# A change to a kernel

A Trainium2 kernel in raw Bass. Each change is traced through the code before it is run; then its result is given, and at the end why.

## The inputs

From the reference program:

~~~python
kernel_name = 'mk_perceiver_d1_seqx_r2_5db698'
~~~

The reference program's inputs, by name, type and shape:

~~~text
x: float32 [8, 128, 512]
ctx_1024: float32 [8, 2048, 512]
mask_BxS2_bk1: bool [8, 2048]
L0_xattn_Wq: float32 [512, 1024]
L0_xattn_Wkv: float32 [512, 2048]
L0_xattn_Wo: float32 [1024, 512]
L0_xattn_bo: float32 [512]
L0_attn_w_cq: float32 [512, 96]
L0_attn_g_qnorm: float32 [96]
L0_attn_w_dq_nope: float32 [96, 512]
L0_attn_w_dq_rope: float32 [96, 1024]
L0_attn_w_ckv: float32 [512, 32]
L0_attn_g_kvnorm: float32 [32]
L0_attn_w_dk_nope: float32 [32, 512]
L0_attn_w_dv: float32 [32, 512]
L0_attn_w_krope: float32 [512, 64]
L0_attn_w_imp: float32 [512, 1]
L0_attn_w_selk: float32 [512, 1536]
L0_attn_w_selv: float32 [512, 512]
L0_attn_w_wink: float32 [512, 1536]
L0_attn_w_winv: float32 [512, 512]
L0_attn_w_gate: float32 [512, 3]
L0_attn_w_proj: float32 [512, 512]
L0_ffn_Wq: float32 [512, 512]
L0_ffn_Wk_c: float32 [512, 128]
L0_ffn_Wv_c: float32 [512, 128]
L0_ffn_Wk: float32 [128, 512]
L0_ffn_Wv: float32 [128, 512]
L0_ffn_Wo: float32 [512, 512]
L0_ffn_W_shared_in: float32 [512, 2048]
L0_ffn_W_shared_out: float32 [1024, 512]
L0_ffn_W1_shared: float32 [512, 2048]
L0_ffn_W2_experts: float32 [8, 1024, 512]
L0_ffn_Wg_gate: float32 [512, 2]
L0_ffn_We_gate: float32 [512, 8]
L0_ffn_group_bias: float32 [2]
L0_ffn_expert_bias: float32 [8]
L0_ffn_norm1_w: float32 [512]
L0_ffn_norm2_w: float32 [512]
~~~

## The kernel

This version passes the check below. Parts that the changes do not touch are left out, as marked.

~~~python
from contextlib import ExitStack
import numpy as np
import concourse.bass as bass
from concourse import mybir
F32 = mybir.dt.float32
F32R = mybir.dt.float32r
I32 = mybir.dt.int32
U8 = mybir.dt.uint8
ALU = mybir.AluOpType
ACT = mybir.ActivationFunctionType
AX = mybir.AxisListType
P = 128
B = 8
D = 512
KC = D // P
TOK = B * P
M = 2048
H = 16
DH = 64
INNER = H * DH
# ... lines 21 to 31 left out
NOPE, ROPE, VH = 32, 64, 32
# ... lines 33 to 64 left out
def flat(ap):
    return ap.rearrange("p k f -> p (k f)")
def stage_queries(nc, x, wq, wkv, ctx_t, ident, q_hi_d, q_lo_d, WKV, C, RAW):
    C_hi, C_lo = C
    with ExitStack() as ctx:
        sb = lambda n, s, d=F32: ctx.enter_context(nc.sbuf_tensor("qa_" + n, s, d))
        sem = lambda n: ctx.enter_context(nc.semaphore("qa_" + n))
        QR = 3
        I = sb("ident", [P, P])
        WQ_hi = sb("wq_hi", [P, KC, INNER], F32R)
        WQ_lo = sb("wq_lo", [P, KC, INNER], F32R)
        X = sb("x", [P, B, D])
        XT_hi = sb("xt_hi", [P, KC, TOK], F32R)
        XT_lo = sb("xt_lo", [P, KC, TOK], F32R)
# ... lines 79 to 87 left out
        vchain, normed, turned, xt_hi, xt_lo = sem("vchain"), sem("normed"), sem("turned"), sem("xt_hi_done"), sem("xt_lo_done")
# ... lines 89 to 105 left out
        def _(sp):
            def load(n):
                if n >= 2:
                    sp.wait_ge(lo_split, n - 1)
                if n < 2:
                    dst = RAW[:, n].rearrange("p k f -> p (k f)").rearrange("p (k f) -> p k f", k=2)
# ... lines 112 to 216 left out
def stage_cross(nc, ctx_t, mask, q_hi_d, q_lo_d, o_t, WKV, C, RAW, wo, OT):
# ... lines 218 to 220 left out
    with ExitStack() as ctx:
        sb = lambda n, s, d=F32: ctx.enter_context(nc.sbuf_tensor(n, s, d))
        sem = lambda n: ctx.enter_context(nc.semaphore(n))
# ... lines 224 to 260 left out
        wo_in = [sem(f"wo_in{j}") for j in range(4)]
        wo_hi, wo_lo, ot_in = sem("wo_hi_done"), sem("wo_lo_done"), sem("ot_in")
        block = ctx.enter_context(nc.Block())
        K, V = "K", "V"
# ... lines 265 to 269 left out
        SL = BS * SLB
# ... lines 271 to 296 left out
        def _(sp):
# ... lines 298 to 324 left out
            def body(i, first, last):
                for s in range(SL):
                    S = i * SL + s
# ... lines 328 to 365 left out
        def _(g):
            for hh in range(2):
                for half in range(2):
                    g.memset(ONES_raw[:, hh, half * DH:(half + 1) * DH], float(hh == half)).then_inc(ones_raw_set, 1)
# ... lines 370 to 380 left out
            def sums(i, s, first):
                hf, blk, GL, kt = place(s)
                S = i * SL + s
                e = E[:, s % 2]
                g.wait_ge(expd, S + 1)
                if blk == 0 and kt == 0:
                    if s >= 0 and (hf or not first):
                        g.wait_ge(es_lo, 4 * i + 2 * hf + GL - 1)
                    g.tensor_tensor(ES[:, GL], e, ZERO[:].broadcast_to([P, 512]), ALU.add).then_inc(summed, 1)
                else:
                    g.wait_ge(summed, S)
                    g.tensor_tensor(ES[:, GL], ES[:, GL], e, ALU.add).then_inc(summed, 1)
            def body(i, first, last):
                for s in range(SL):
                    S = i * SL + s
# ... lines 396 to 421 left out
        def _(a):
            def evac_hi(u, par, kind, n, stacked):
# ... lines 424 to 426 left out
                a.copy(kv_slice(True, kind, n), ps_view(par, kind)).then_inc(kv_hi, 1)
            for u, (kind, n) in enumerate(AHEAD):
                evac_hi(u, u, kind, n, k_landed(0, 0, n - 2) if n >= 2 else None)
            def group_steps(i, s, first):
                s %= SL
                for n in after(s, 3):
                    if n >= 0 or not first:
# ... lines 434 to 437 left out
                        a.copy(ES_hi[:], ES[:, n % 2]).then_inc(es_hi, 1)
                for n in after(s, 4):
                    if n >= 0 or not first:
# ... lines 441 to 445 left out
                        for hh in range(2):
                            a.copy(T1[hh * DH:(hh + 1) * DH], o4[0:DH, :, hh, 1, :]).then_inc(o_copied, 1)
                            a.copy(T2[hh * DH:(hh + 1) * DH], o4[DH:P, :, hh, 0, :]).then_inc(o_copied, 1)
            def exps(i, s, first):
                S = i * SL + s
                a.wait_ge(clipped, S + 1)
                early = first and s < 2
                if not early:
                    a.wait_ge(pv_done, S - 1)
                sc = SC[:, s % 2].rearrange("p (j q) -> p j q", j=GRP)
                a.activation(E2[:, s % 2, :, 0, :], sc, ACT.Exp, scale=DH ** -0.5).then_inc(exp_hi, 1)
                if not early:
                    a.wait_ge(e_lo, S - 1)
                    a.wait_ge(summed, S - 1)
                a.activation(E[:, s % 2], SC[:, s % 2], ACT.Exp, scale=DH ** -0.5).then_inc(expd, 1)
            def body(i, first, last):
                for s in range(SL):
                    S = i * SL + s
# ... lines 464 to 466 left out
                    a.wait_ge(scored, S + 1)
                    a.copy(RIGHT[:], halves[:, :, 1, :]).then_inc(right_out, 1)
                    if s or not first:
                        exps(i, s - 1, first)
                    if has_split(s, last):
# ... lines 472 to 475 left out
                        a.copy(C_hi[:, n % 2, k, :], RAW[:, n % 2, k, :]).then_inc(chi_done, 1)
                    if last and s in WO_AT:
# ... lines 478 to 480 left out
                        a.wait_ge(wo_in[j], 16)
                        a.copy(quarter(WO_hi, j), quarter(WO_raw, j)).then_inc(wo_hi, 1)
# ... lines 483 to 489 left out
        def _(v):
# ... lines 491 to 501 left out
            def group_steps(i, s, first):
# ... lines 503 to 512 left out
                for n in after(s, 6):
                    if n >= 0 or not first:
                        v.wait_ge(totalled, 4 * i + n + 1)
                        v.reciprocal(flat(REC[:]), ps_o[:, 2 * (n % 2), 0:2 * P]).then_inc(rec_done, 1)
# ... lines 517 to 523 left out
            def body(i, first, last):
                for s in range(SL):
                    S = i * SL + s
# ... lines 527 to 529 left out
                    v.wait_ge(right_out, S + 1)
                    v.tensor_tensor(halves[:, :, 0, :], halves[:, :, 0, :], RIGHT[:], ALU.add).then_inc(halves_added, 1)
                    if not (first and s < 2):
                        v.wait_ge(expd, S - 1)
                    v.wait_ge(halves_added, S + 1)
# ... lines 535 to 549 left out
        def _(t):
# ... lines 551 to 562 left out
            def values(s, i, S, first):
                hf, blk, GL, kt = place(s)
                t.wait_ge(e_lo, S + 1)
# ... lines 566 to 588 left out
            def body(i, first, last):
                for s in range(SL):
                    S = i * SL + s
# ... lines 592 to 599 left out
                    if s or not first:
                        t.wait_ge(clipped, S)
# ... lines 602 to 634 left out
def stage_front(nc, x, o_t, x1_d, wts, tables, keep, ROWS, prefetch, WA, RAW, OT):
# ... lines 636 to 638 left out
    XT_hi, XT_lo, S3, GQ, MEAN = keep
    with ExitStack() as ctx:
        sb = lambda n, s, d=F32: ctx.enter_context(nc.sbuf_tensor("t_" + n, s, d))
        I = sb("ident", [P, P])
# ... lines 643 to 651 left out
        bank = lambda n, w=512, rows=P: ps[0:rows, n * 512:n * 512 + w]
        sems = {}
        def done(n):
            if n not in sems:
                sems[n] = ctx.enter_context(nc.semaphore("t_" + n))
# ... lines 657 to 669 left out
        def _(sp):
# ... lines 671 to 681 left out
            for dst, src in pieces:
                sp.dma_start(dst, src).then_inc(const_in, 16)
            for b in range(2, B):
# ... lines 685 to 689 left out
                if b == 2:
                    for dst, src in prefetch:
                        sp.dma_start(dst, src).then_inc(prefetched, 16)
# ... lines 693 to 699 left out
        def _(g):
            g.memset(MEAN, 1.0 / P).then_inc(setup, 1)
            for b in range(B):
                par = b % 2
                if b:
# ... lines 705 to 707 left out
                    g.tensor_tensor(OT_lo[:, par], flat(OT[:, par]), OT_hi[:, par].bitcast(F32), ALU.subtract).then_inc(ot_lo, 1)
# ... lines 709 to 713 left out
        def _(a):
            def split(b):
# ... lines 716 to 718 left out
                a.copy(OT_hi[:, b % 2], flat(OT[:, b % 2])).then_inc(ot_hi, 1)
            split(0)
            split(1)
            for k in STEPS:
                if k + 2 < B:
                    split(k + 2)
                if 0 <= k - 1 < B:
                    b = k - 1
                    a.wait_ge(x_turned, b + 1)
                    a.copy(XT_hi[:, :, b * P:(b + 1) * P], bank(2 + b % 2).rearrange("p (k f) -> p k f", k=KC)).then_inc(xt_hi, 1)
                if k == B - 1:
                    a.wait_ge(prefetched, 16 * len(prefetch))
                    a.wait_ge(xo_done, B)
                    for c0, c1 in PARTS:
                        a.copy(WA[0][:, :, c0:c1], RAW[:, :, c0:c1]).then_inc(round_hi, 1)
        @block.vector
        def _(v):
# ... lines 736 to 738 left out
            v.tensor_tensor(OT_lo[:, 0], flat(OT[:, 0]), OT_hi[:, 0].bitcast(F32), ALU.subtract).then_inc(ot_lo, 1)
# ... lines 740 to 768 left out
        def _(t):
            for k in STEPS:
# ... lines 771 to 791 left out
                if 0 <= k - 2 < B:
                    b = k - 2
                    if b == 0:
                        t.wait_ge(const_in, 16 * NC)
# ... lines 796 to 803 left out
def stage_attend(nc, wts, tables, keep, S, O2, RAW, WA, w_proj, PROJ_RAW):
    w_dqn, w_dqr, w_dkn, w_dv, w_selk, w_selv, w_wink, w_winv = wts
    ident, rope, causal = tables
    XT_hi, XT_lo, S3, GQ, MEAN = keep
    with ExitStack() as ctx:
        sb = lambda n, s, d=F32: ctx.enter_context(nc.sbuf_tensor("a_" + n, s, d))
# ... lines 810 to 815 left out
        I = sb("ident", [P, P])
        ROPE_T = sb("rope", [P, 2, ROPE])
# ... lines 818 to 825 left out
        QT = sb("qt", [QK, 2, G4, P])
        K3T = sb("k3t", [QK, 2, G4, 3, P])
        PT = sb("pt", [P, 12, P])
        NQ = flat(S[:, 0])[:, 0:B * (QL + KVL)].rearrange("p (b f) -> p b f", b=B)
        KR = S[:].rearrange("p n m f -> p (n m f)")[:, TOK:2 * TOK].rearrange("p (n b f) -> p n b f", n=2, b=B)
        R = flat(PT[:]).rearrange("p (a n d) -> p a n d", a=2, n=12)
# ... lines 832 to 834 left out
        bank = lambda n, w=512, rows=P: ps[0:rows, n * 512:n * 512 + w]
        sem = lambda n: ctx.enter_context(nc.semaphore("a_" + n))
        const_in, w_in, dq_in, w_hi_done, w_lo_done, kr_set = (sem(n) for n in
            ("const_in", "w_in", "dq_in", "w_hi_done", "w_lo_done", "kr_set"))
        pw_in, pw_hi, pw_lo = sem("pw_in"), sem("pw_hi_done"), sem("pw_lo_done")
        vchain, hchain = sem("vchain"), sem("hchain")
# ... lines 841 to 843 left out
        ks_copied, kw_copied, vv_copied, q_copied, roped = sem("ks_copied"), sem("kw_copied"), sem("vv_copied"), sem("q_copied"), sem("roped")
# ... lines 845 to 856 left out
        def ring_copy(a, g, u):
            kind, b, n = u
            src = bank(4 + index[u] % 3)
            a.wait_ge(ring_done, len(RING) * g + index[u] + 1)
            if kind == "p":
                if b > 0:
                    a.wait_ge(pv_done, B * g + b)
                a.copy(flat(PT[:, 4 * n:4 * n + 4]), src).then_inc(ring_copied, 1)
            else:
                dst = QT[:, b % 2] if n == Q_ else K3T[:, b % 2, :, n, :]
                a.copy(dst, src[0:QK].rearrange("p (h f) -> p h f", h=G4)).then_inc(ring_copied, 1)
# ... lines 868 to 871 left out
        def _(sp):
            def load_w(g):
                for dst, src in round_weights((w_selk, w_wink, w_selv, w_winv), RAW, g):
                    sp.dma_start(dst, src).then_inc(w_in, 16)
# ... lines 876 to 881 left out
            for dst, src in ((I[:], ident), (ROPE_T[:], rope), (CAUSAL[:], causal)):
                sp.dma_start(dst, src).then_inc(const_in, 16)
# ... lines 884 to 896 left out
        def _(g_):
            g_.wait_ge(kr_done, 2)
            for b in range(B):
                g_.tensor_copy(T4[:, b, K1_, :, NOPE:], KRT[:, b:b + 1, :].broadcast_to([P, G4, ROPE])).then_inc(kr_set, 1)
            def body(g, first, last):
                each = lambda t: t.unsqueeze(2).broadcast_to([P, 12, P])
                for k in range(B + 2):
                    if k >= 2:
                        b = k - 2
                        g_.wait_ge(rec_done, B * g + b + 1)
                        g_.tensor_tensor(S[:, b % 3], S[:, b % 3], each(rec[:, b % 2]), ALU.mult).then_inc(s_scaled, 1)
                    if k < B:
                        g_.wait_ge(s_maxed, B * g + k + 1)
                        g_.tensor_tensor(S[:, k % 3], S[:, k % 3], each(mx[:, k % 2]), ALU.subtract).then_inc(s_shifted, 1)
            rounds(body)
        @block.scalar
        def _(a):
            def split(n):
                a.wait_ge(w_in, 64 * n)
                for c0, c1 in PARTS:
                    a.copy(W_hi[:, :, c0:c1], RAW[:, :, c0:c1]).then_inc(w_hi_done, 1)
            def copy_keys(g, b):
                a.wait_ge(ks_done, B * g + b + 1)
                a.copy(T4[:, b, KS_].rearrange("p h d -> p (h d)"), bank(b % 2, GK)).then_inc(ks_copied, 1)
                a.wait_ge(kw_done, B * g + b + 1)
                a.copy(T4[:, b, KW_].rearrange("p h d -> p (h d)"), bank(2 + b % 2, GK)).then_inc(kw_copied, 1)
# ... lines 923 to 925 left out
            def copy_ranks():
                for n, (dst, w, turned) in enumerate(((NQT, QL, nq_turned), (CKT, KVL, ck_turned))):
                    a.wait_ge(turned, 1)
                    a.copy(dst, ps[0:w, (6 - 2 * n) * 512:(8 - 2 * n) * 512]).then_inc(nqt_copied, 1)
            def body(g, first, last):
# ... lines 931 to 934 left out
                for b in range(B):
# ... lines 936 to 943 left out
                    for n, at in ((1, 0), (2, GV), (0, 3 * GV)):
                        a.copy(V3[:, b, n], heads(vb[:, at:at + GV], G4)).then_inc(vv_copied, 1)
                    a.copy(T4[:, b, K1_, :, 0:NOPE], heads(vb[:, 2 * GV:3 * GV], G4)).then_inc(vv_copied, 1)
                if last:
                    a.wait_ge(pw_in, 16)
                    a.copy(PW_hi, PROJ_RAW).then_inc(pw_hi, 1)
                else:
                    split(g + 1)
                for k in STEPS:
# ... lines 953 to 955 left out
                    if 1 <= k <= B:
                        b = k - 1
                        a.wait_ge(s_shifted, B * g + b + 1)
                        a.activation(flat(S[:, b % 3]), flat(S[:, b % 3]), ACT.Exp, scale=QK ** -0.5).then_inc(s_expd, 1)
# ... lines 960 to 963 left out
        def _(v):
# ... lines 965 to 969 left out
            v.wait_ge(const_in, 48)
            h = Chain(v, hchain, 0, 0)
            def normalise_ranks():
# ... lines 973 to 979 left out
                for r, s_ in enumerate((slice(0, QL), slice(QL, QL + KVL))):
                    w = s_.stop - s_.start
                    h.link(v.tensor_tensor(NQ[:, :, s_], S3[:, :, s_], ms[:, 1, r * B:(r + 1) * B].unsqueeze(2).broadcast_to([P, B, w]), ALU.mult))
                    v.tensor_tensor(NQ[:, :, s_], NQ[:, :, s_], GQ[:, s_].unsqueeze(1).broadcast_to([P, B, w]), ALU.mult).then_inc(nq_done, 1)
            def shared_keys_and_gates():
# ... lines 985 to 987 left out
                v.tensor_tensor(gs[:, 0], means, ms[:, 0, 0:B].unsqueeze(2).broadcast_to([P, B, 3]), ALU.subtract).then_inc(gate_shifted, 1)
# ... lines 989 to 996 left out
            def gates():
# ... lines 998 to 1000 left out
                v.tensor_tensor(GATE[:], gs[:, 1], ms[:, 0, B:2 * B].unsqueeze(2).broadcast_to([P, B, 3]), ALU.mult).then_inc(gate_set, 1)
# ... lines 1002 to 1007 left out
            def body(g, first, last):
                c = Chain(v, vchain, g, 3 * B)
                link = c.link
                for b in range(B):
# ... lines 1012 to 1020 left out
                    v.tensor_tensor(R[:, 0], x_, ROPE_T[:, 0:1, :].broadcast_to([P, 12, ROPE]), ALU.mult)
                    link(v.tensor_tensor(R[:, 1], x_, ROPE_T[:, 1:2, :].broadcast_to([P, 12, ROPE]), ALU.mult))
                    v.tensor_tensor(x_[:, :, 0:H_], R[:, 0, :, 0:H_], R[:, 1, :, H_:], ALU.add)
                    v.tensor_tensor(x_[:, :, H_:], R[:, 0, :, H_:], R[:, 1, :, 0:H_], ALU.add).then_inc(roped, 1)
# ... lines 1025 to 1029 left out
                for k in STEPS:
                    if 0 <= k - 2 < B:
                        b = k - 2
                        v.wait_ge(s_expd, B * g + b + 1)
                        link(v.tensor_reduce(rec[:, b % 2], S[:, b % 3], AX.X, ALU.add))
                        link(v.reciprocal(rec[:, b % 2], rec[:, b % 2]))
                        r4 = rec[:, b % 2].rearrange("p (h i) -> p h i", i=3)
                        v.tensor_tensor(r4, r4, GATE[:, b:b + 1, :].broadcast_to([P, 4, 3]), ALU.mult).then_inc(rec_done, 1)
                    if k < B:
                        b = k
                        v.wait_ge(s_done, B * g + b + 1)
                        v.tensor_tensor(S[:, b % 3].rearrange("p (a i) f -> p a (i f)", a=4),
                                        ps[:, 0:4 * 512].rearrange("p (a f) -> p a f", a=4)[:, :, 0:3 * P],
                                        flat(CAUSAL[:]).unsqueeze(1).broadcast_to([P, 4, 3 * P]), ALU.add).then_inc(s_read, 1)
                        v.wait_ge(s_read, B * g + b + 1)
                        v.tensor_reduce(mx[:, b % 2], S[:, b % 3], AX.X, ALU.max).then_inc(s_maxed, 1)
# ... lines 1046 to 1052 left out
        def _(t):
            def dense(out, b, w0, w1):
                n = 0
                for k in range(KC):
                    for x_, w in ((XT_lo, W_hi), (XT_hi, W_lo), (XT_hi, W_hi)):
# ... lines 1058 to 1069 left out
            def turn_ranks():
                t.wait_ge(const_in, 48)
# ... lines 1072 to 1079 left out
            def body(g, first, last):
# ... lines 1081 to 1106 left out
                t.wait_ge(roped, B * (g + 1))
                if first:
                    t.wait_ge(const_in, 48)
                    t.wait_ge(kr_set, B)
                for k in STEPS:
# ... lines 1112 to 1118 left out
                    if k >= LAGB:
                        b = k - LAGB
                        t.wait_ge(s_scaled, B * g + b + 1)
                        for n in range(3):
                            u = ("p", b, n)
                            ring_free(g, u)
                            for j in range(4):
                                mm = t.transpose(bank(4 + index[u] % 3)[:, j * P:(j + 1) * P], S[:, b % 3, 4 * n + j, :], I[:])
# ... lines 1127 to 1135 left out
                    if k >= LAGB:
# ... lines 1137 to 1140 left out
                        for i in range(3):
                            for j in range(G4):
                                mm = t.matmul(bank(7, P)[j * VH:(j + 1) * VH], V3[:, b, i, j, :], PT[:, 3 * j + i, :],
# ... lines 1144 to 1157 left out
def stage_project(nc, x1_d, x2_d, ident, ROWS, XT_hi, XT_lo, WA, compress, WC, wq, WQ_raw):
    with ExitStack() as ctx:
        sb = lambda n, s, d=F32: ctx.enter_context(nc.sbuf_tensor("p_" + n, s, d))
        I = sb("ident", [P, P])
        W_hi, W_lo = (flat(w[:])[:, 0:KC * D].rearrange("p (k f) -> p k f", k=KC) for w in WA)
        WC_raw, WC_hi, WC_lo = WC
        OT_hi = sb("ot_hi", [P, 4, D], F32R)
        OT_lo = sb("ot_lo", [P, 4, D], F32R)
        X1 = sb("x1", [P, B, D])
        X2 = sb("x2", [P, 4, D])
# ... lines 1168 to 1170 left out
        ps = ctx.enter_context(nc.psum_tensor("p_ps", [P, 8 * 512], F32))
        bank = lambda n: ps[:, n * 512:(n + 1) * 512]
        sem = lambda n: ctx.enter_context(nc.semaphore("p_" + n))
        ident_in, wc_in, wq_in, wc_hi_done, wc_lo_done, vchain = (sem(n) for n in ("ident_in", "wc_in", "wq_in", "wc_hi_done", "wc_lo_done", "vchain"))
# ... lines 1175 to 1178 left out
        block = ctx.enter_context(nc.Block())
# ... lines 1180 to 1197 left out
        def _(g):
            g.wait_ge(wc_hi_done, 1)
            g.tensor_tensor(flat(WC_lo[:]), flat(WC_raw[:]), flat(WC_hi[:]).bitcast(F32), ALU.subtract).then_inc(wc_lo_done, 1)
        @block.scalar
        def _(a):
            for k in STEPS:
                if k == HB:
                    a.wait_ge(wc_in, 32)
                    a.copy(flat(WC_hi[:]), flat(WC_raw[:])).then_inc(wc_hi_done, 1)
                for b in pair(k):
                    if b >= 4:
                        a.wait_ge(y_done, b - 3)
                    a.copy(OT_hi[:, b % 4], ROWS[:, b]).then_inc(ot_hi, 1)
                for b in pair(k - 2):
                    a.wait_ge(x_turned, b + 1)
                    a.copy(XT_hi[:, :, b * P:(b + 1) * P], bank(6 + b % 2).rearrange("p (k f) -> p k f", k=KC)).then_inc(xt_hi, 1)
        @block.vector
        def _(v):
            c = Chain(v, vchain, 0, 0)
            for k in STEPS:
# ... lines 1218 to 1235 left out
                for b in pair(k - 2):
                    v.wait_ge(xt_hi, b + 1)
                    s_ = slice(b * P, (b + 1) * P)
                    v.tensor_tensor(XT_lo[:, :, s_], bank(6 + b % 2).rearrange("p (k f) -> p k f", k=KC), XT_hi[:, :, s_].bitcast(F32),
# ... lines 1240 to 1264 left out
HF = D // H
DC = D // 4
HID = 1024
META_W = 16
GROUPS_E, EPG = 2, 4
# ... lines 1270 to 1276 left out
def stage_ffn_attend(nc, wts, tables, ROWS, XT_hi, XT_lo, LG, prefetch, WC, RAW, W4):
    _, _, _, wk, wv, wo, wg, we, g_bias, e_bias, norm1 = wts
    ident, rope_t = tables
    with ExitStack() as ctx:
        sb = lambda n, s, d=F32: ctx.enter_context(nc.sbuf_tensor("g_" + n, s, d))
        HALF = 512
        NL = GROUPS_E + E_ALL
        I = sb("ident", [P, P])
        ROPE_T = sb("rope", [P, 2, P])
        BIAS = sb("bias", [P, NL])
        N1 = sb("n1", [P, D])
        WG = sb("wg", [P, KC, NL])
# ... lines 1289 to 1304 stand in the diff
        OT_lo = sb("ot_lo", [P, D], F32R)
        stats = sb("stats", [P, 6])
        mom = sb("mom", [P, B, 2])
        rs = sb("rs", [P, 4, 4])
        LT = sb("lt", [NL, TOK])
# ... lines 1310 to 1324 stand in the diff
        STEPS = range(B + 4)
        NORMS = {B: range(0, 4), B + 1: range(4, 6), B + 2: range(6, 8)}
        TURNS = {k + 1: bs for k, bs in NORMS.items()}
        at = lambda k: 0 <= k < B
        VALUES = {0: range(0, 4), 1: range(4, 8)}
        NC = 7
# ... lines 1331 to 1337 stand in the diff
                      (N1[:], norm1.partition_broadcast(P)), (WG[:, :, 0:GROUPS_E], rows(wg)), (WG[:, :, GROUPS_E:], rows(we)))
            assert len(pieces) == NC
            for dst, src in pieces:
                sp.dma_start(dst, src).then_inc(const_in, 16)
            for dst, src in prefetch:
# ... lines 1343 to 1359 stand in the diff
                w_ = S[b % 3]
                g.wait_ge(s_expd, H * (b + 1))
                if b:
                    g.wait_ge(summed, b)
                g.tensor_tensor(SS[:], w_[:, :, 0:P // 2], w_[:, :, P // 2:], ALU.add).then_inc(halved, 1)
                g.wait_ge(halved, 2 * b + 1)
                g.tensor_tensor(SS[:, :, 0:P // 4], SS[:, :, 0:P // 4], SS[:, :, P // 4:], ALU.add).then_inc(halved, 1)
                g.wait_ge(rec_done, b + 1)
                g.tensor_tensor(w_, w_, sm[:, b % 2].unsqueeze(2).broadcast_to([P, H, P]), ALU.mult).then_inc(scaled, 1)
        @block.scalar
        def _(a):
            a.copy(flat(WQ_hi[:]), flat(RAW[:])).then_inc(wq_hi_done, 1)
            for n in range(4):
                a.wait_ge(c_done, n + 1)
# ... lines 1374 to 1381 stand in the diff
                    b = k - 2
                    for n in range(4):
                        a.wait_ge(p_turned, 4 * b + n + 1)
                        if b:
                            a.wait_ge(pv_done, b)
                        a.copy(flat(PT[:, 4 * n:4 * n + 4]), bank(5 - n % 2)).then_inc(pt_copied, 1)
                if at(k):
                    a.wait_ge(maxed, 2 * k + 2)
                    if k == 1:
                        a.wait_ge(wq_lo_done, 2)
                    if k >= 3:
                        a.wait_ge(p_turned, 4 * (k - 2))
                    for h in range(H):
                        a.activation(S[k % 3][:, h], ps[:, h * P:(h + 1) * P], ACT.Exp, scale=HF ** -0.5,
                                     bias=mx[:, k % 2, h:h + 1]).then_inc(s_expd, 1)
                for b in VALUES.get(k, ()):
                    a.wait_ge(v_done, b + 1)
                    a.copy(V[:, b], bank(4 + b % 4)).then_inc(v_copied, 1)
                if at(k - 2):
# ... lines 1401 to 1404 left out
                    a.copy(OT_hi[:], bank(6)).then_inc(ot_hi, 1)
                for b in TURNS.get(k, ()):
                    a.wait_ge(f_turned, b + 1)
                    a.copy(XT_hi[:, :, b * P:(b + 1) * P], bank(b % 4).rearrange("p (k f) -> p k f", k=KC)).then_inc(xt_hi, 1)
            for t in range(2):
                a.wait_ge(logits_done, t + 1)
                a.copy(LT[:, t * HALF:(t + 1) * HALF], bank(t)[0:NL]).then_inc(lt_copied, 1)
        @block.vector
        def _(v):
            c = Chain(v, vchain, 0, 0)
# ... lines 1415 to 1435 stand in the diff
                    v.tensor_reduce(mx[:, k % 2], ps[:, 0:4 * 512].rearrange("p (h f) -> p h f", f=P), AX.X, ALU.max).then_inc(maxed, 1)
                    v.wait_ge(maxed, 2 * k + 1)
                    v.tensor_scalar(mx[:, k % 2], mx[:, k % 2], -HF ** -0.5, None, ALU.mult).then_inc(maxed, 1)
                if at(k - 1):
                    b = k - 1
                    v.wait_ge(halved, 2 * (b + 1))
                    v.tensor_reduce(sm[:, b % 2], SS[:, :, 0:P // 4], AX.X, ALU.add).then_inc(summed, 1)
                    v.wait_ge(summed, b + 1)
                    v.reciprocal(sm[:, b % 2], sm[:, b % 2]).then_inc(rec_done, 1)
# ... lines 1445 to 1453 left out
                for b in TURNS.get(k, ()):
                    s_ = slice(b * P, (b + 1) * P)
                    v.wait_ge(xt_hi, b + 1)
                    v.tensor_tensor(XT_lo[:, :, s_], bank(b % 4).rearrange("p (k f) -> p k f", k=KC), XT_hi[:, :, s_].bitcast(F32),
# ... lines 1458 to 1469 left out
            v.tensor_tensor(LG[:], bank(2, NL * B).rearrange("p (b n) -> p n b", b=B), BIAS[:].unsqueeze(2).broadcast_to([P, NL, B]),
# ... lines 1471 to 1473 left out
        def _(t_):
            def exact(out, pairs):
                n, steps = 0, 3 * len(pairs)
                for (x_hi, x_lo), (w_hi, w_lo) in pairs:
                    for l, r in ((x_lo, w_hi), (x_hi, w_lo), (x_hi, w_hi)):
                        mm = t_.matmul(out, l, r, start=n == 0, stop=n == steps - 1)
                        n += 1
                return mm
            half = lambda t: slice(t * HALF, (t + 1) * HALF)
            for n in range(4):
                f_ = slice(n // 2 * DC, (n // 2 + 1) * DC)
                exact(bank(n), [((WC_hi[:, k, f_], WC_lo[:, k, f_]), (XT_hi[:, k, half(n % 2)], XT_lo[:, k, half(n % 2)]))
# ... lines 1486 to 1506 stand in the diff
                    mm = t_.transpose(out[:, j * P:(j + 1) * P], src[:, j * P:(j + 1) * P], I[:])
                return mm
            def turn_weights(b, n):
                if n == 0:
                    t_.wait_ge(scaled, b + 1)
                    t_.wait_ge(v_copied, B)
                if 4 * b + n >= 2:
                    t_.wait_ge(pt_copied, 4 * b + n - 1)
                turn(bank(5 - n % 2), flat(S[b % 3][:, 4 * n:4 * n + 4])).then_inc(p_turned, 1)
            for k in STEPS:
                if at(k - 2):
                    turn_weights(k - 2, 0)
                    turn_weights(k - 2, 1)
                if at(k):
                    if k:
                        t_.wait_ge(s_expd, H * k)
                    for h in range(H):
                        q_ = slice(h % 4 * HF, (h % 4 + 1) * HF)
                        mm = t_.matmul(bank(h % 4)[:, h // 4 * P:(h // 4 + 1) * P], QT[q_, h // 4, k * P:(k + 1) * P],
# ... lines 1526 to 1532 stand in the diff
                        t_.matmul(bank(4 + b % 4), CT[:, 1, b * P:(b + 1) * P], WV[:], start=True, stop=True).then_inc(v_done, 1)
                if at(k - 2):
                    b = k - 2
                    turn_weights(b, 2)
                    turn_weights(b, 3)
                    t_.wait_ge(pt_copied, 4 * (b + 1))
                    if b:
                        t_.wait_ge(ot_lo, b)
                    for h in range(H):
                        n = h % 4 * 4 + h // 4
                        q_ = slice(h % 4 * HF, (h % 4 + 1) * HF)
                        mm = t_.matmul(bank(6)[q_, h // 4 * P:(h // 4 + 1) * P], V[:, b, h * HF:(h + 1) * HF], PT[:, n, :],
                                       start=True, stop=True)
                    mm.then_inc(pv_done, 1)
                if at(k - 3):
                    b = k - 3
                    if b == 0:
                        t_.wait_ge(wq_lo_done, 2)
# ... lines 1551 to 1553 left out
                    exact(bank(7), [((OT_hi[:, j * P:(j + 1) * P], OT_lo[:, j * P:(j + 1) * P]), (WQ_hi[:, j], WQ_lo[:, j]))
                                    for j in range(KC)]).then_inc(y_done, 1)
                for b in TURNS.get(k, ()):
                    t_.wait_ge(xf_done, b + 1)
                    if b == 0:
                        t_.wait_ge(s_expd, H * B)
# ... lines 1560 to 1564 left out
            for t in range(2):
                exact(bank(t)[0:NL], [((WG_hi[:, j], WG_lo[:, j]), (XT_hi[:, j, half(t)], XT_lo[:, j, half(t)])) for j in range(KC)]
# ... lines 1567 to 1572 left out
def hidden_piece(w, RAW, j, q):
    dst = RAW[:, q].rearrange("p (s k f) -> p s k f", s=2, k=KC)
    rows = w.rearrange("(k p) n -> p k n", p=P)
    return [(dst[:, s], rows[:, :, s * HID + j * P:s * HID + (j + 1) * P]) for s in range(2)]
def stage_dense(nc, x2_d, xs_d, bs_d, ms_d, wts, order, norm2, ROWS, XT_hi, XT_lo, META, LG, RAW, W_hi, out):
    w_in, w_out, w1, w2 = wts
    with ExitStack() as ctx:
        sb = lambda n, s, d=F32: ctx.enter_context(nc.sbuf_tensor("d_" + n, s, d))
        sem = lambda n: ctx.enter_context(nc.semaphore("d_" + n))
        HK = HID // P
        PW = 2 * D
        TH = TOK // 512
        EH = D // 2
# ... lines 1586 to 1588 left out
        HB_hi, HB_lo = (flat(XT_lo[:])[:, n * HK * P:(n + 1) * HK * P].rearrange("p (k f) -> p k f", k=HK) for n in range(2))
        SG = sb("sg", [P, 2, 512])
        HS = sb("hs", [P, 2, 512])
        N2 = sb("n2", [P, D])
        XS = SG
        X2 = flat(XT_hi[:]).bitcast(F32).rearrange("p (b f) -> p b f", b=B)
# ... lines 1595 to 1598 left out
        BEFORE, TOKEN, EDGE, I = (ORDER[:, a:b] for a, b in ((0, P), (P, P + B), (P + B, P + 2 * B + 1), (P + 2 * B + 1, 2 * P + 2 * B + 1)))
        EARLIER = ORDER[:, 2 * P + 2 * B + 1:].rearrange("p (i j) -> p i j", i=EPG)
        SEL = sb("sel", [P, 1, B])
        RK = flat(HS[:])[:, 0:2 * EPG * EPG * B].rearrange("p (a i j b) -> p a i j b", a=2, i=EPG, j=EPG)
        G = flat(HS[:])[:, 2 * EPG * EPG * B:][:, 0:30 * B].rearrange("p (n b) -> p n b", b=B)
# ... lines 1604 to 1617 left out
        ps = ctx.enter_context(nc.psum_tensor("d_ps", [P, 8 * 512], F32))
        bank = lambda n: ps[:, n * 512:(n + 1) * 512]
# ... lines 1620 to 1623 left out
        n2_in, order_in, vchain = sem("n2_in"), sem("order_in"), sem("vchain")
# ... lines 1625 to 1631 left out
        block = ctx.enter_context(nc.Block())
# ... lines 1633 to 1648 left out
        def _(sp):
            def hidden_group(w, G, j):
                for q in range(GP):
                    sp.wait_ge(w_lo_done, GP * (G - 1) + q + 1)
                    for dst, src in hidden_piece(w, RAW, j + q, q):
                        sp.dma_start(dst, src).then_inc(raw_in[q], 16)
# ... lines 1655 to 1659 left out
            def expert_group(u):
                p, o = UNITS[u]
                for q in range(GP):
                    sp.wait_ge(w_lo_done, GP * (u + 4) + q + 1)
                    dst = RAW[:, q].rearrange("p (k g f) -> p k g f", k=2, g=GROUPS_E)
                    for g in range(GROUPS_E):
                        src = w2[EPG * g + p].rearrange("(k p) n -> p k n", p=P)
                        sp.dma_start(dst[:, :, g, :], src[:, 2 * q:2 * q + 2, o * EH:(o + 1) * EH]).then_inc(raw_in[q], 16)
# ... lines 1668 to 1689 left out
        def _(g):
# ... lines 1691 to 1694 left out
            def split(G, r):
                for q in range(GP):
                    g.wait_ge(raw_in[q], raw_value(G))
                    region_free(g, G, q)
                    g.tensor_tensor(W_hi[:, r, q], RAW[:, q], ZERO[:].broadcast_to([P, PW]), ALU.add).then_inc(w_hi_done, 1)
                    g.wait_ge(w_hi_done, GP * G + q + 1)
                    g.tensor_tensor(W_lo[:, r, q], RAW[:, q], W_hi[:, r, q].bitcast(F32), ALU.subtract).then_inc(w_lo_done, 1)
            def scatter(dst, src, b, sent):
                g.indirect_dma_start(dst, bass.IndirectOffsetOnAxis(ap=POS[:, b:b + 1], axis=0), src, None).then_inc(sent, 16)
# ... lines 1704 to 1735 left out
        def _(a):
            def branch(n0):
                with a.Fori(0, 2) as i:
                    for q in range(GP):
                        for t in range(TH):
# ... lines 1741 to 1744 left out
                            a.copy(HT_hi[:, bass.ds(GP * i + q, 1), t * 512:(t + 1) * 512].rearrange("p o f -> p (o f)"), HS[:, t]).then_inc(h_hi, 1)
            for q in range(GP):
                a.copy(W_hi[:, A_, q], RAW[:, q]).then_inc(w_hi_done, 1)
# ... lines 1748 to 1750 left out
            for j in range(B):
                a.wait_ge(xs_turned, j + 1)
                a.copy(XT_hi[:, :, j * P:(j + 1) * P], bank(j % 2).rearrange("p (k f) -> p k f", k=KC)).then_inc(xs_hi, 1)
# ... lines 1754 to 1757 left out
            a.copy(HB_hi.rearrange("p k (o f) -> p k o f", o=1), HT_hi[:].rearrange("p k (t f) -> p k t f", f=P)[:, :, bass.ds(edge, 1), :]
                   ).then_inc(hb_done, 1)
        @block.vector
        def _(v):
            c = Chain(v, vchain, 0, 0)
            link = c.link
            def route():
                L = lambda a, n=1: LG[:, a:a + n, :]
                each = lambda ap, n: ap.broadcast_to([P, n, B])
# ... lines 1767 to 1786 left out
                pj, pi = (p_.unsqueeze(n).broadcast_to([P, EPG, EPG, B]) for n in (1, 2))
                link(v.tensor_tensor(RK[:, 0], pj, pi, ALU.is_gt))
                link(v.tensor_tensor(RK[:, 1], pj, pi, ALU.is_equal))
                link(v.tensor_tensor(RK[:, 1], RK[:, 1], EARLIER.unsqueeze(3).broadcast_to([P, EPG, EPG, B]), ALU.mult))
# ... lines 1791 to 1847 left out
            for b in range(B):
                v.wait_ge(out_done, b + 1)
                v.tensor_tensor(ROWS[:, b], bank(4 + b % 4), ROWS[:, b], ALU.add).then_inc(added, 1)
                for j in range(2 * b, min(2 * b + 2, B)):
                    v.wait_ge(xs_hi, j + 1)
                    v.tensor_tensor(XT_lo[:, :, j * P:(j + 1) * P], bank(j % 2).rearrange("p (k f) -> p k f", k=KC),
                                    XT_hi[:, :, j * P:(j + 1) * P].bitcast(F32), ALU.subtract).then_inc(xs_lo, 1)
# ... lines 1855 to 1991 left out
def program(nc, x, ctx_t, mask, ident, rope, causal, rope_t, order, wq, wkv, front, attend, w_proj, ffn, dense, norm2, out):
# ... lines 1993 to 2001 left out
    with ExitStack() as ctx:
        sb = lambda n, s, d=F32: ctx.enter_context(nc.sbuf_tensor(n, s, d))
        WA_ = sb("wa", [P, 2, KC, TOK], F32R)
        WA = WA_[:, 0], WA_[:, 1]
        XT_hi = sb("xt_hi", [P, KC, TOK], F32R)
        XT_lo = sb("xt_lo", [P, KC, TOK], F32R)
        RAW = sb("raw", [P, 2, KC, BLK])
        ROUND_RAW = RAW[:].rearrange("p n k f -> p (n k f)").rearrange("p (k f) -> p k f", k=KC)
        WKV = WA, (XT_hi, XT_lo)
        with ExitStack() as late:
            with ExitStack() as inner:
                sb_in = lambda n, s, d=F32: inner.enter_context(nc.sbuf_tensor(n, s, d))
# ... lines 2014 to 2021 left out
            with ExitStack() as inner:
                sb_in = lambda n, s, d=F32: inner.enter_context(nc.sbuf_tensor(n, s, d))
                S = sb_in("s", [P, 3, 12, P])
# ... lines 2025 to 2032 left out
        with ExitStack() as middle:
            sb_in = lambda n, s, d=F32: middle.enter_context(nc.sbuf_tensor(n, s, d))
# ... lines 2035 to 2040 left out
            W4 = [WA_[:, n // 2].rearrange("p k f -> p (k f)")[:, n % 2 * KC * D:(n % 2 + 1) * KC * D].rearrange("p (k f) -> p k f", k=KC) for n in range(4)]
# ... lines 2042 to 2066 left out
    ctx = np.asarray(inputs["ctx_1024"]).reshape(B * M // BLK, BLK, KC, P)
# ... lines 2068 to 2082 left out
~~~

## The check

Each version is built for the chip and then run in the instruction-level simulator with its race detector on. The run must end, and the outputs must be finite and agree with the reference within bounds. A version can fail by a data race, a semaphore race, a deadlock, NaN or inf, wrong values, a read of memory that it has not written, or a refusal by the build. The simulator fills memory that was never written with NaN and refuses most reads of bytes that still belong to an earlier tile.

## Change 1, to the kernel above

~~~diff
--- before.py
+++ after.py
@@ -1289,16 +1289,20 @@
         WG_hi = sb("wg_hi", [P, KC, NL], F32R)
         WG_lo = sb("wg_lo", [P, KC, NL], F32R)
         WC_raw, WC_hi, WC_lo = WC
-        WQ_hi, WQ_lo, WS_hi, WS_lo = W4
-        WK = sb("wk", [P, 2, D])
+        WQ_hi, WQ_lo = W4[0:2]
+        NB = 4
+        WK = sb("wk", [P, D])
         WV = sb("wv", [P, D])
         CT = sb("ct", [P, 2, TOK])
         QT = sb("qt", [P, KC, TOK])
         KT_ = sb("kt", [P, KC, TOK])
         V = sb("v", [P, B, D])
         PT = sb("pt", [P, H, P])
-        R = flat(PT[:]).rearrange("p (r s f) -> p r s f", r=2, s=2)
-        S = (sb("s", [P, H, P])[:], RAW[:].rearrange("p k (h f) -> p (k h) f", f=P), CT[:].rearrange("p a (h f) -> p (a h) f", f=P))
+        R = flat(PT[:]).rearrange("p (n f) -> p n f", n=NB)
+        S0 = sb("s", [P, H, P])
+        PLAIN = flat(S0[:]).rearrange("p (n f) -> p n f", n=NB)
+        SWAPPED = V[:, 0:NB]
+        S = (S0[:], RAW[:].rearrange("p k (h f) -> p (k h) f", f=P), CT[:].rearrange("p a (h f) -> p (a h) f", f=P))
         mx = sb("mx", [P, 2, H])
         sm = sb("sm", [P, 2, H])
         OT_hi = sb("ot_hi", [P, D], F32R)
@@ -1310,15 +1314,16 @@
         SS = flat(WC_raw[:]).rearrange("p (h f) -> p h f", h=H)
         ps = ctx.enter_context(nc.psum_tensor("g_ps", [P, 8 * 512], F32))
         bank = lambda n, w=512: ps[:, n * 512:n * 512 + w]
-        names = """const_in wkv_in wo_in wq_hi_done wq_lo_done swapped k_swapped vchain
-            c_done ct_copied two_done multiplied roped v_done v_copied
+        names = """const_in wkv_in wo_in wq_hi_done wq_lo_done plain_copied turned_by_cos turned_by_sin vchain
+            c_done ct_copied one_done roped v_done v_copied
             s_done maxed s_expd p_turned pt_copied pv_done scaled ot_hi ot_lo y_done y_read xf_done f_turned xt_hi xt_lo
             logits_done lt_copied logits_turned logits_read wg_hi_done wg_lo_done halved summed rec_done prefetched""".split()
         sems = {n: ctx.enter_context(nc.semaphore("g_" + n)) for n in names}
-        (const_in, wkv_in, wo_in, wq_hi_done, wq_lo_done, swapped, k_swapped, vchain,
-         c_done, ct_copied, two_done, multiplied, roped, v_done, v_copied,
+        (const_in, wkv_in, wo_in, wq_hi_done, wq_lo_done, plain_copied, turned_by_cos, turned_by_sin, vchain,
+         c_done, ct_copied, one_done, roped, v_done, v_copied,
          s_done, maxed, s_expd, p_turned, pt_copied, pv_done, scaled, ot_hi, ot_lo, y_done, y_read, xf_done, f_turned, xt_hi,
          xt_lo, logits_done, lt_copied, logits_turned, logits_read, wg_hi_done, wg_lo_done, halved, summed, rec_done, prefetched) = (sems[n] for n in names)
+        swap_in = [ctx.enter_context(nc.semaphore(f"g_swap_in{n}")) for n in range(NB)]
         block = ctx.enter_context(nc.Block())
         UNITS = [(w, c, t) for w in ("q", "k") for c in range(KC) for t in range(2)]
         NU = len(UNITS)
@@ -1331,7 +1336,7 @@
         @block.sync
         def _(sp):
             rows = lambda w: w.rearrange("(k p) n -> p k n", p=P)
-            sp.dma_start(WK[:, 0], wk).then_inc(wkv_in, 16)
+            sp.dma_start(WK[:], wk).then_inc(wkv_in, 16)
             sp.dma_start(WV[:], wv).then_inc(wkv_in, 16)
             pieces = ((I[:], ident), (ROPE_T[:], rope_t),
                       (BIAS[:, 0:GROUPS_E], g_bias.partition_broadcast(P)), (BIAS[:, GROUPS_E:], e_bias.partition_broadcast(P)),
@@ -1343,17 +1348,21 @@
                 sp.dma_start(dst, src).then_inc(prefetched, 16)
             sp.wait_ge(wq_lo_done, 1)
             sp.dma_start(RAW[:], rows(wo)).then_inc(wo_in, 16)
+            for u in range(NU):
+                sp.wait_ge(plain_copied, u + 1)
+                if u >= NB:
+                    sp.wait_ge(roped, u - NB + 1)
+                for n in range(2):
+                    sp.dma_start(SWAPPED[n::2, u % NB, :], PLAIN[1 - n::2, u % NB, :]).then_inc(swap_in[u % NB], 16)
             if prefetch:
                 sp.wait_ge(prefetched, 16 * len(prefetch))
         @block.gpsimd
         def _(g):
-            g.wait_ge(wkv_in, 32)
-            for n in range(2):
-                g.tensor_copy(WK[:, 1, n::2], WK[:, 0, 1 - n::2]).then_inc(k_swapped, 1)
             for u, (w, c, t) in enumerate(UNITS):
-                g.wait_ge(multiplied, 2 * (u + 1))
+                g.wait_ge(turned_by_cos, u + 1)
+                g.wait_ge(turned_by_sin, u + 1)
                 dst = (QT if w == "q" else KT_)[:, c, t * HALF:(t + 1) * HALF]
-                g.tensor_tensor(dst, R[:, u % 2, 0], R[:, u % 2, 1], ALU.add).then_inc(roped, 1)
+                g.tensor_tensor(dst, R[:, u % NB], SWAPPED[:, u % NB], ALU.add).then_inc(roped, 1)
             g.wait_ge(wq_hi_done, 2)
             g.tensor_tensor(flat(WQ_lo[:]), flat(RAW[:]), flat(WQ_hi[:]).bitcast(F32), ALU.subtract).then_inc(wq_lo_done, 1)
             for b in range(B):
@@ -1374,8 +1383,12 @@
                 a.copy(CT[:, n // 2, n % 2 * HALF:(n % 2 + 1) * HALF], bank(n)).then_inc(ct_copied, 1)
             a.wait_ge(const_in, 16 * NC)
             a.copy(flat(WG_hi[:]), flat(WG[:])).then_inc(wg_hi_done, 1)
+            for u in range(NU):
+                a.wait_ge(one_done, u + 1)
+                if u >= NB:
+                    a.wait_ge(swap_in[u % NB], 32 * (u // NB))
+                a.copy(PLAIN[:, u % NB], bank(4 + u % NB)).then_inc(plain_copied, 1)
             a.wait_ge(wo_in, 16)
-            a.wait_ge(two_done, NU)
             a.copy(flat(WQ_hi[:]), flat(RAW[:])).then_inc(wq_hi_done, 1)
             for k in STEPS:
                 if at(k - 2):
@@ -1415,21 +1428,21 @@
             link = c.link
             v.wait_ge(wq_hi_done, 1)
             v.tensor_tensor(flat(WQ_lo[:]), flat(RAW[:]), flat(WQ_hi[:]).bitcast(F32), ALU.subtract).then_inc(wq_lo_done, 1)
-            v.wait_ge(wq_lo_done, 1)
-            for dst, src in ((WS_hi, WQ_hi), (WS_lo, WQ_lo)):
-                for n in range(2):
-                    v.tensor_copy(dst[:, :, n::2], src[:, :, 1 - n::2]).then_inc(swapped, 1)
             v.wait_ge(const_in, 16 * NC)
             v.wait_ge(wg_hi_done, 1)
             v.tensor_tensor(flat(WG_lo[:]), flat(WG[:]), flat(WG_hi[:]).bitcast(F32), ALU.subtract).then_inc(wg_lo_done, 1)
-            for u in range(NU):
-                v.wait_ge(two_done, u + 1)
+            by_table = lambda out, x, s: v.tensor_tensor(out.rearrange("p (b f) -> p b f", f=P), x.rearrange("p (b f) -> p b f", f=P),
+                                                         ROPE_T[:, s:s + 1].broadcast_to([P, HALF // P, P]), ALU.mult)
+            for u in range(NU + 2):
+                if u < NU:
+                    v.wait_ge(one_done, u + 1)
+                    if u >= NB:
+                        v.wait_ge(roped, u - NB + 1)
+                    by_table(R[:, u % NB], bank(4 + u % NB), 0).then_inc(turned_by_cos, 1)
                 if u >= 2:
-                    v.wait_ge(roped, u - 1)
-                for s in range(2):
-                    v.tensor_tensor(R[:, u % 2, s].rearrange("p (b f) -> p b f", f=P),
-                                    bank(4 + 2 * (u % 2) + s).rearrange("p (b f) -> p b f", f=P),
-                                    ROPE_T[:, s:s + 1].broadcast_to([P, HALF // P, P]), ALU.mult).then_inc(multiplied, 1)
+                    n = u - 2
+                    v.wait_ge(swap_in[n % NB], 32 * (n // NB + 1))
+                    by_table(SWAPPED[:, n % NB], SWAPPED[:, n % NB], 1).then_inc(turned_by_sin, 1)
             for k in STEPS:
                 if at(k):
                     v.wait_ge(s_done, k + 1)
@@ -1486,21 +1499,20 @@
                                 for k in range(KC)]).then_inc(c_done, 1)
             for u, (w, c, t) in enumerate(UNITS):
                 if u == 0:
-                    t_.wait_ge(swapped, 4)
+                    t_.wait_ge(wq_lo_done, 1)
                 if w == "k" and c == 0 and t == 0:
-                    t_.wait_ge(k_swapped, 2)
+                    t_.wait_ge(wkv_in, 32)
                     t_.wait_ge(ct_copied, 4)
-                if u >= 2:
-                    t_.wait_ge(multiplied, 2 * (u - 1))
+                if u >= NB:
+                    t_.wait_ge(turned_by_cos, u - NB + 1)
+                    t_.wait_ge(plain_copied, u - NB + 1)
                 f_ = slice(c * P, (c + 1) * P)
-                for s in range(2):
-                    out = bank(4 + 2 * (u % 2) + s)
-                    if w == "q":
-                        hi, lo = ((WQ_hi, WQ_lo), (WS_hi, WS_lo))[s]
-                        mm = exact(out, [((hi[:, k, f_], lo[:, k, f_]), (XT_hi[:, k, half(t)], XT_lo[:, k, half(t)])) for k in range(KC)])
-                    else:
-                        mm = t_.matmul(out, WK[:, s, f_], CT[:, 0, half(t)], start=True, stop=True)
-                mm.then_inc(two_done, 1)
+                out = bank(4 + u % NB)
+                if w == "q":
+                    mm = exact(out, [((WQ_hi[:, k, f_], WQ_lo[:, k, f_]), (XT_hi[:, k, half(t)], XT_lo[:, k, half(t)])) for k in range(KC)])
+                else:
+                    mm = t_.matmul(out, WK[:, f_], CT[:, 0, half(t)], start=True, stop=True)
+                mm.then_inc(one_done, 1)
             t_.wait_ge(roped, NU)
             def turn(out, src):
                 for j in range(KC):
@@ -1526,7 +1538,8 @@
                                        KT_[q_, h // 4, k * P:(k + 1) * P], start=True, stop=True)
                     mm.then_inc(s_done, 1)
                 if k in VALUES:
-                    t_.wait_ge(multiplied, 2 * NU)
+                    t_.wait_ge(turned_by_cos, NU)
+                    t_.wait_ge(plain_copied, NU)
                     for b in VALUES[k]:
                         if b >= 4:
                             t_.wait_ge(v_copied, b - 3)
~~~

### Trace

1. Hunks in order.
 - Buffers: `WQ_hi, WQ_lo = W4[0:2]`; `WK` shrinks to `[P, D]`. `R` becomes four 512-wide slots in `PT`, `PLAIN` four slots in `S0`, and `SWAPPED` is `V[:, 0:NB]`.
 - Semaphores: `swapped`, `k_swapped`, `two_done`, `multiplied` go. `plain_copied`, `turned_by_cos`, `turned_by_sin`, `one_done` and four `swap_in` come.
 - Sync: direct `WK` load; two partition-swapping DMAs per unit.
 - GpSimd: weight swap removed; adds `R` and `SWAPPED`.
 - Scalar: copies banks 4..7 to `PLAIN`; the `two_done` wait goes.
 - Vector: cosine product from PSUM, then sine product in `SWAPPED` two units later.
 - Tensor: one output per unit in `bank(4 + u % NB)`; new waits, also before the value matmuls.

2. Shapes and sizes. `PT` and `S0` hold 16*128 = 2048 words per partition, so four slots of 512 fit. `V[:, 0:4]` is also [128, 4, 512]. `HALF` is 512, one full PSUM bank. `UNITS` has 2*4*2 = 16 entries. `WK` shrinks, so space does not grow. Net semaphores rise by four; the 256 on the core, of which some are reserved, are not threatened by this stage's printed list.

3. Is the swap the same function? Before, weight column 2i took column 2i+1 and the reverse, so the second product's output rows were swapped in pairs. Now `SWAPPED[n::2, u % NB, :]` takes `PLAIN[1 - n::2, u % NB, :]`: n=0 sends odd rows to even, n=1 even to odd. Each `c` chunk starts at a multiple of 128, so no pair crosses a chunk. The sine table then multiplies, and GpSimd adds. The partition step sits in dim 0 of the DMA, the dimension from which the Trainium skill's DMA page says the DGE takes partitions. GpSimd's operands `R` and `SWAPPED` are SBUF, as it needs. Values agree.

4. DMA counts. Does a partial count satisfy `swap_in`? Unit 0 adds 16+16 = 32; vector waits `32 * (n // NB + 1)` = 32, the full sum. Unit 4 reuses slot 0: scalar waits `32 * (u // NB)` = 32 before overwriting `PLAIN`, and sync waits `plain_copied` 5 and `roped` 1 before issuing. `roped` 1 follows vector's 32 wait. Hence no increment of unit 4 can help the earlier wait. Unit 15 ends slot 3 at 128, and the last sine wait asks 32*4 = 128.

5. Slot reuse. `R` slot 0 is rewritten by vector at u=4 after `roped` 1, when GpSimd has read it. `SWAPPED` slot 0 is rewritten by DMA after the same value. Vector's in-place sine product is signalled by `turned_by_sin`, which GpSimd awaits with `turned_by_cos`; both operands of its add are therefore complete.

6. Can the ring stop? At vector u=4, `roped` 1 is needed; that needs sine n=0, executed at vector u=2. At u=2 sine needs DMA 0, which needs `plain_copied` 1 only. Tensor u=4 needs both counters at 1. The middle trip u=9 needs `roped` 6, unit 5, whose sine ran at u=7. The tail u=16, 17 issues sines 14 and 15. Every dependency points backwards.

7. Removed waits. `two_done` NU before scalar's second `WQ_hi` copy is replaced by the loop's `one_done` 16. GpSimd's later `WQ_lo` write follows `wq_hi_done` 2, itself after `one_done` 16. Tensor gets `wq_lo_done` 1 at u=0 and `wkv_in` 32 at the first k unit, covering `WK` and `WV`. The second increment of `wq_lo_done` comes long after that first wait, so it cannot meet it.

8. Later owners of borrowed buffers. `V` is copied after `v_done`, whose matmuls follow `t_.wait_ge(roped, NU)`. `S0` is written by the exponentials after `maxed`, which waits on `s_done`, behind `roped` 16 as well. `PT` is filled at k=2. All readers of the borrowed slots precede `roped` 16. The value banks 4..7 additionally wait on `turned_by_cos` and `plain_copied`.

9. Who reads a result bank, and in what order? Scalar runs `a.wait_ge(one_done, u + 1)` and `a.copy(PLAIN[:, u % NB], bank(4 + u % NB))`. Vector runs `v.wait_ge(one_done, u + 1)` and `by_table(R[:, u % NB], bank(4 + u % NB), 0)`. At u=0 both are released by the same value 1 and both read all 512 columns and 128 partitions of bank 4. Vector does not await `plain_copied`; scalar does not await `turned_by_cos`. For u >= 4 the extra waits are `swap_in` of unit u-4 for scalar and `roped` u-3 for vector, neither of which orders the two reads of unit u.

10. Does read against read matter? The Trainium skill's PSUM page says that two different engines on one bank and quadrant collide, reads with reads included, and that the hardware raises an error and returns wrong data instead of arbitrating. The next tensor write does wait for both readers, so the exposed pair is just these two. At u=0 both engines have finished their short preambles while twelve matmuls run, so they start nearly together and each streams 512 elements. Elsewhere the printed code orders such pairs: `v.wait_ge(xt_hi, b + 1)` precedes vector's read of a bank that scalar copied.

11. Weighing. Arithmetic, counts, slot reuse and lifetimes close. The unordered scalar and vector reads of bank 4 at unit 0, repeated on every unit, are the first fault and a PSUM bank conflict. If the detector ignored pairs of reads, nothing else found would stop the version. The forecast is a data race through the bank conflict.

Verdict before the run: it fails with a data race (chance of passing: 40 in 100).

### Result

The version failed with a data race.

~~~text
PsumBankConflict: PSUM bank conflict (core 0): Activation READ(g_ps) and the earlier DVE READ(g_ps) both use PSUM bank 4, partitions 0-31, and nothing orders them: the earlier instruction is DVE instruction #2990 and engine Activation is only synchronized with DVE instructions through #2988.
Prior Instruction I-35125 : DVE TensorTensor wait:S[g_one_done]>=1 out=[dt.float32@g_pt_set:[[2048, 128], [1, 512]]] in=[dt.float32@g_ps_set+2048:[[4096, 128], [1, 512]], dt.float32@g_rope_set:[[256, 128], [0, 4], [1, 128]]] op=AluOpType.mult  update:S[g_turned_by_cos]++1
Current Instruction I-34779 : ACT TensorCopy wait:S[g_one_done]>=1 out=[dt.float32@g_s_set:[[2048, 128], [1, 512]]] in=[dt.float32@g_ps_set+2048:[[4096, 128], [1, 512]]]  update:S[g_plain_copied]++1
Prior Instruction Traceback:
  File
~~~

## Trying a fix

Steps 9 and 10 found this fault. The message's `by_table` read (prior, DVE, I-35125) and `PLAIN` copy (current, Activation, I-34779) share bank 4 and only `g_one_done`>=1. Vector must await `plain_copied` `u + 1`, as its later reads await `xt_hi`.

~~~diff
--- before.py
+++ after.py
@@ -1437,4 +1437,5 @@
                 if u < NU:
                     v.wait_ge(one_done, u + 1)
+                    v.wait_ge(plain_copied, u + 1)
                     if u >= NB:
                         v.wait_ge(roped, u - NB + 1)
~~~

Each cosine read now follows scalar's completed read of the same bank, for all 16 units. The new risk is a cycle: `plain_copied` `u + 1` needs the swap of unit u-4, which needs `roped` u-7, whose sine product ran at vector step u-6. Tensor's unit u needs only unit u-4's reads. All edges point backwards. The semaphore and space totals stay unchanged. What remains is a hidden fault in a left-out line. Chance of passing: 88 in 100.

The patched version passed the check.

The pass confirms that, with vector's read ordered after scalar's copy, the check finds no further fault; the patched version was not run on a chip. The patch cures the fault and gives up the overlap of the two reads. Making scalar wait for `turned_by_cos`, `u + 1`, would order them too, but was not run. The forecast's "needs only unit u-4's reads" is too narrow: at unit 0 tensor also waits for `wq_lo_done` 1, and at the first k unit for `wkv_in` 32 and `ct_copied` 4.

## Why change 1 failed

The deciding rule is in the Trainium skill's PSUM page: two different engines on one bank and quadrant collide, reads against reads included. In the passing kernel vector was the only printed reader of these unit results: `two_done` released its two products, and scalar made no `PLAIN` copy. The chip raises `PSUM_COLLISION`, and colliding readers mostly get wrong data. A chip would be harmed whenever the two reads overlap.

The trace in hindsight. The forecast was right. Step 9 decided it by finding that one value releases both engines on the same bank, and step 10 supplied the rule.

Step 10's claim that both engines start nearly together is an estimate of timing; the message rests on the missing order alone. Step 11's doubt whether the detector ignores pairs of reads is settled for two engines' unordered reads of one PSUM bank and quadrant: it does not. The pass of the patched version agrees with the swap, the `swap_in` counts, the slot reuse and the absence of a deadlock in steps 3 to 8, as far as the simulator goes. The trace named no second fault, and the run showed none.

To carry over. When a change gives a PSUM result a second reader on another engine, check that one read is ordered after the other's completion; a shared wait on the matmul's semaphore leaves both free to read the same bank and quadrant at once. The same holds for any two accesses by different engines to one bank and quadrant, reads or writes, whichever columns they touch.
